# A change to a kernel

A Trainium2 kernel in raw Bass. Each change is traced through the code before it is run; then its result is given, and at the end why.

## The inputs

From the reference program:

~~~python
kernel_name = 'mk_vit_tower_cls_d1_tok_img768_r4_6041c1'
~~~

The reference program's inputs, by name, type and shape:

~~~text
x: float32 [32, 3, 112, 112]
cls_tok: float32 [1, 1, 192]
L0_tok_pl_w: float32 [192, 3, 16, 16]
L0_tok_pl_b: float32 [192]
L0_tok_pl_dw: float32 [192, 1, 3, 3]
L0_tok_pl_pw: float32 [192, 192, 1, 1]
L0_tok_pl_pwb: float32 [192]
L0_tok_pg_w1: float32 [192, 768, 1, 1]
L0_tok_pg_b1: float32 [192]
L0_tok_pg_dw: float32 [192, 1, 3, 3]
L0_tok_pg_pw: float32 [192, 192, 1, 1]
L0_tok_pg_pwb: float32 [192]
L0_tok_pg_w2: float32 [192, 192, 1, 1]
L0_tok_pg_b2: float32 [192]
L0_tok_alpha: float32 [1, 192, 1, 1]
L0_tok_f1_dw: float32 [192, 1, 3, 3]
L0_tok_f1_pw: float32 [192, 192, 1, 1]
L0_tok_f1_pwb: float32 [192]
L0_tok_f2_dw: float32 [192, 1, 3, 3]
L0_tok_f2_pw: float32 [192, 192, 1, 1]
L0_tok_f2_pwb: float32 [192]
L0_tok_f3_dw: float32 [192, 1, 3, 3]
L0_tok_f3_pw: float32 [192, 192, 1, 1]
L0_tok_f3_pwb: float32 [192]
L0_tok_ln_g: float32 [192]
L0_tok_ln_b: float32 [192]
L0_tok_cls: float32 [1, 1, 192]
L0_attn_w_qkv: float32 [192, 576]
L0_attn_w_out: float32 [192, 192]
L0_ffn_moe0_W1: float32 [192, 768]
L0_ffn_moe0_b1: float32 [768]
L0_ffn_moe0_W2: float32 [768, 192]
L0_ffn_moe0_b2: float32 [192]
L0_ffn_A1_W: float32 [5, 192, 768]
L0_ffn_A1_b: float32 [5, 768]
L0_ffn_A2_W: float32 [5, 768, 192]
L0_ffn_A2_b: float32 [5, 192]
L0_ffn_G_W: float32 [6, 192, 2]
L0_ffn_mids: int32 [64]
~~~

## The kernel

This version passes the check below. Parts that the changes do not touch are left out, as marked.

~~~python
from contextlib import ExitStack
import numpy as np
import concourse.bass as bass
from concourse import mybir
from concourse.alu_op_type import AluOpType as ALU
F32 = mybir.dt.float32
ACT = mybir.ActivationFunctionType
AXX = mybir.AxisListType.X
B, CIN, IMG, PATCH, D = 32, 3, 112, 16, 192
G = IMG // PATCH
NTOK = G * G
S = NTOK + 2
# ... lines 13 to 19 left out
HD = D // 2
NH, DH = 12, 16
HP = NH // 2
NG, GI = 8, 4
NT = B // 2
# ... lines 25 to 27 left out
HC = HID // 128
# ... lines 29 to 44 left out
def vit_tower(nc, x, plw, w1k, had, pww, vec, bcw, cst, wqk, wout, mw1, mw2, a1, a2, gw, out_main, out_cls, h2x):
    ctx = ExitStack()
    with ctx:
        def sb(name, cols, parts=128):
            return ctx.enter_context(nc.sbuf_tensor(name, [parts, cols], F32))
        def sem(name):
            return ctx.enter_context(nc.semaphore(name))
# ... lines 52 to 68 left out
        BC = sb("BC", 7 * D)
# ... lines 70 to 83 left out
        D3A = mixreg[:, 0:B * ROWS]
        D3P = mixreg[:, B * ROWS:B * ROWS + B // 2 * ROWS]
# ... lines 86 to 96 left out
        HE = [g2reg[:, i * HC * 2 * HD:(i + 1) * HC * 2 * HD].rearrange("p (c r n) -> p c r n", c=HC, r=2)
# ... lines 98 to 105 left out
        TOK = sb("TOK", 2 * 2 * 3 * B, HD)
# ... lines 107 to 109 left out
        EU = sb("EU", 4 * D, 96)
        ER = sb("ER", 4 * D, 96)
        GT = sb("GT", 64, 96)
# ... lines 113 to 125 left out
        BF3, LNG, LNB, MB2, EB3, EB4, EBK = (BC[:, i * D:(i + 1) * D] for i in range(7))
        def v(name, i=0):
            return V[:, VEC[name][0] + i:VEC[name][0] + i + 1]
        PSUM = ctx.enter_context(nc.psum_tensor("PSUM", [128, 8, 512], F32))
# ... lines 130 to 162 left out
        h2x_stored, hc_loaded, gate_done, gate_max, gate_exp, gate_dve = (
            sem("h2x_stored"), sem("hc_loaded"), sem("gate_done"), sem("gate_max"), sem("gate_exp"), sem("gate_dve"))
        e1_done, e1_read, e2_done, e_mix, cls_stored = (
            sem("e1_done"), sem("e1_read"), sem("e2_done"), sem("e_mix"), sem("cls_stored"))
# ... lines 167 to 194 left out
        def shifted(ap, dy, dx, inp):
            ys = slice(max(0, dy), G + min(0, dy)) if inp else slice(max(0, -dy), G - max(0, dy))
# ... lines 197 to 204 left out
        def bank(n, cols, parts=slice(0, 128)):
            return PSUM[parts, bank_of(n), 0:cols]
# ... lines 207 to 212 left out
        def _(sp):
# ... lines 214 to 235 left out
            with sp.Fori(0, NG - 1) as g:
# ... lines 237 to 241 left out
            for a in range(3):
                for r in range(2):
                    row = (2 * a + r - 2) % NCLS
                    sp.dma_start(HC2[B * a:B * a + B, r * D:(r + 1) * D], h2x[row, :, :, :].rearrange("e t c -> (e t) c")).then_inc(hc_loaded, 16)
            store(NG - 1)
            sp.wait_ge(e_mix, 8)
            sp.dma_start(out_cls, ER[:, 2 * D:4 * D]).then_inc(cls_stored, 16)
            sp.wait_ge(cls_stored, 16)
            sp.wait_ge(y_free, 16 * (NG + 1))
        @block.tensor
        def _(pe):
            def mm(out, lhsT, rhs, start, stop):
                return nc.tensor.matmul(out, lhsT, rhs, start=start, stop=stop)
# ... lines 255 to 259 left out
            def haar_weights():
                pe.wait_ge(ld_had, 32)
                for j, (m, c0, nco) in enumerate(((0, 0, 2), (0, 2, 1), (1, 0, 2), (1, 2, 1))):
                    for h in range(2):
                        last = mm(bank(j, nco * D), HAD[:, h, m * 128:(m + 1) * 128],
                                  W1K[:, h, c0:c0 + nco, :], h == 0, h == 1)
                    last.then_inc(acc_done, 1)
            def embed(c):
# ... lines 268 to 271 left out
                for j, w0 in enumerate((0, DA, 2 * DA)):
# ... lines 273 to 275 left out
                    for k in range(KC):
                        last = mm(bank(n + j, CT), WE[:, k, w0:w0 + 128], X[:, c, k, :], k == 0, k == KC - 1)
                    last.then_inc(acc_done, 1)
            def pointwise(layer, i):
# ... lines 280 to 282 left out
                if layer in ("loc", "g"):
                    pe.wait_ge(tap, taps_done(("dw", 2 * i + 1)))
                    b = ("loc", "g").index(layer)
                    half = slice(DB * b, DB * b + DB)
                    a_in = [DWA[:, b, 2 * i + j, :] for j in range(2)]
                    b_in = [(half, DWM[half, 2 * i + j, :]) for j in range(2)]
                else:
# ... lines 290 to 298 left out
                    b_in = [(slice(DB * j, DB * j + DB), src[DB * j:DB * j + DB, 4 + i, :]) for j in range(2)]
                for j in range(2):
                    free_bank(n + j)
                    half, rhs = b_in[j]
                    mm(bank(n + j, CT), wa[:, 0:DA], a_in[j], True, False)
                    mm(bank(n + j, CT), wb[half, 0:DA], rhs, False, True).then_inc(acc_done, 1)
                free_bank(n + 2)
                outs = [PSUM[DB * j:DB * j + DB, bank_of(n + 2), 0:CT] for j in range(2)]
                if layer in ("loc", "g"):
                    for j in range(2):
                        mm(outs[j], wa[:, DA:D], a_in[j], True, False)
                    for j in range(2):
                        half, rhs = b_in[j]
                        last = mm(outs[j], wb[half, DA:D], rhs, False, True)
                else:
                    mm(bank(n + 2, CT), wd, src[:, 4 + i, :], True, False)
                    for j in range(2):
                        last = mm(outs[j], wa[:, DA:D], a_in[j], False, True)
                last.then_inc(acc_done, 1)
            def depthwise(layer, i):
# ... lines 319 to 326 left out
                mm(acc, DG[:, layer - 1, 4, :], src, True, False)
                for j, (dy, dx) in enumerate(SHIFTS):
                    last = mm(shifted(acc, dy, dx, False), DG[:, layer - 1, (dy + 1) * 3 + dx + 1, :],
                              shifted(src, dy, dx, True), False, j == len(SHIFTS) - 1)
                last.then_inc(acc_done, 1)
            def f3_tiles(i, q):
# ... lines 333 to 338 left out
                for u in range(2):
                    t = 8 * i + 2 * q + u
                    half = slice(DB * (q // 2), DB * (q // 2) + DB)
                    at = (8 * i + 2 * (t % 4)) * ROWS
                    out = PSUM[:, bank_of(n + q), u * D:(u + 1) * D]
                    mm(out, D3A[:, 2 * t * ROWS:(2 * t + 2) * ROWS], wa, True, False)
                    last = mm(out, D3P[half, at:at + 2 * ROWS], wb[half, :], False, True)
# ... lines 346 to 362 left out
            def halves(n, cols):
                return PSUM[0:HD, n, 0:2 * cols].rearrange("p (k n) -> p k n", k=2)
# ... lines 365 to 379 left out
            def q_or_k(g, which):
# ... lines 381 to 384 left out
                for m in range(2):
                    for k in range(2):
                        last = mm(out[:, m, :], WQK[:, (k * 4 + which * 2 + m) * HD:(k * 4 + which * 2 + m + 1) * HD],
                                  XT[:, k * GI * S:(k + 1) * GI * S], k == 0, k == 1)
                last.then_inc((q_done, k_done)[which], 1)
            def kt(g):
# ... lines 391 to 393 left out
                for n in range(2):
                    for i in range(2):
                        for k in range(2):
                            last = nc.tensor.transpose(PSUM[:, 4 + n, i * D + k * HD:i * D + (k + 1) * HD],
                                                       KT2[:, k * GI + 2 * n + i, :, :], IDN[0:HD, 0:HD])
                    last.then_inc(kt_done, 1)
            def scores(g, u):
# ... lines 401 to 403 left out
                for k in range(2):
                    for e in range(2):
                        last = mm(PSUM[ROWS * e:ROWS * e + ROWS, 2 + k, 0:HP * S], QT[:, k, 2 * u + e, :],
                                  BD[:, k, 2 * u + e, :, :], True, True)
                last.then_inc(s_done, 1)
            def transpose_probs(g, u):
# ... lines 410 to 415 left out
                for a in range(HP):
                    last = nc.tensor.transpose(PSUM[:, 4 + a // 3, (a % 3) * 128:(a % 3 + 1) * 128],
                                               P[:, u, 2 * a:2 * a + 2, :], IDN)
                last.then_inc(pt_done, 1)
            def attend(g, u, ahead):
# ... lines 421 to 428 left out
                for a in range(HP):
                    for e in range(2):
                        last = mm(PSUM[ROWS * e:ROWS * e + ROWS, 0, a * 34:(a + 1) * 34],
                                  PT[:, a, ROWS * e:ROWS * e + ROWS], KV[:, 2 * u + e, 2 * a:2 * a + 2, :], True, True)
                last.then_inc(av_done, 1)
            def transpose_out(g, u, ahead):
# ... lines 435 to 438 left out
                for k in range(2):
                    last = nc.tensor.transpose(PSUM[0:HD, n, k * 128:(k + 1) * 128], OTOK[:, k * HD:(k + 1) * HD], IDN)
                last.then_inc(ot_done, 1)
            def project(g, u):
                wait(pe, ot_ready, times(g, 2, u + 1))
                if u == 1:
                    wait(pe, h2_ready, times(g, 2, 1))
                for k in range(2):
                    last = mm(PSUM[:, 1, 0:D], OT[:, k * 128:(k + 1) * 128], WOUT[:, k * D:(k + 1) * D], k == 0, k == 1)
                last.then_inc(proj_done, 1)
            def ffn_up(g, j):
                if j == 0:
                    wait(pe, x2_ready, times(g, 1, 1))
                    wait(pe, gelu_done, times(g, 3))
                elif j == 1:
                    wait(pe, y_ready, times(g, 1))
                else:
                    wait(pe, gelu_done, times(g, 3, 1))
                x2 = X2T[:, :].rearrange("p (k i j) -> p k i j", k=2, i=GI)
                for c in (2 * j, 2 * j + 1):
                    for k in range(2):
                        last = mm(PSUM[:, 6 + j % 2, (c % 2) * GI * NMAIN:(c % 2 + 1) * GI * NMAIN],
                                  MW1[:, k * HID + c * 128:k * HID + (c + 1) * 128], x2[:, k, :, 0:NMAIN],
                                  k == 0, k == 1)
                last.then_inc(f1_done, 1)
            def ffn_down(g, u):
                if u == 0:
                    wait(pe, gelu_done, times(g, 3, 3))
                for c in range(HC):
                    last = mm(PSUM[:, 7, u * D:(u + 1) * D], HIDT[:, c, 2 * u:2 * u + 2, :],
                              MW2[:, c * D:(c + 1) * D], c == 0, c == HC - 1)
                if u == 1:
                    last.then_inc(f2_done, 1)
            def body(g, ahead, ffn, down):
                scores(g, 0)
                if ahead:
                    t1(g + 1)
                if down:
                    ffn_down(g - 2, 1)
                if ffn:
                    t2(g - 1)
                else:
                    f3_tiles(NPAIR - 1, 0)
                scores(g, 1)
                if ahead:
                    q_or_k(g + 1, 0)
                if ffn:
                    ffn_up(g - 1, 0)
                    ffn_up(g - 1, 1)
                else:
                    f3_tiles(NPAIR - 1, 1)
                transpose_probs(g, 0)
                if ahead:
                    q_or_k(g + 1, 1)
                attend(g, 0, ahead)
                transpose_probs(g, 1)
                if ffn:
                    ffn_up(g - 1, 2)
                else:
                    f3_tiles(NPAIR - 1, 2)
                transpose_out(g, 0, ahead)
                attend(g, 1, ahead)
                if ahead:
                    kt(g + 1)
                project(g, 0)
                transpose_out(g, 1, ahead)
                if ffn:
                    ffn_down(g - 1, 0)
                else:
                    f3_tiles(NPAIR - 1, 3)
                project(g, 1)
            pe.wait_ge(ld_cst, 16)
            pe.wait_ge(ld_attn, 32)
            pe.wait_ge(ld_moe, 32)
            pe.wait_ge(acc_read, LAST)
            t1(0)
            q_or_k(0, 0)
            q_or_k(0, 1)
            kt(0)
            pe.wait_ge(pads_zero, 2)
            body(0, True, False, False)
            pe.wait_ge(acc_read, NUNITS)
            body(1, True, True, False)
            with pe.Fori(2, NG - 1) as g:
                body(g, True, True, True)
# ... lines 524 to 529 stand in the diff
            for r in range(2):
                for a in range(3):
                    for k in range(2):
# ... lines 533 to 540 stand in the diff
                nb = 1 + n if n < 5 else n - 4
                if n >= 5:
                    pe.wait_ge(e1_read, n - 4)
                for c in range(c0, c1):
                    for k in range(2):
                        rhs = TOKv[:, k, :, a, :] if a < 3 else TOKv[:, k, a - 3, :, :]
                        last = mm(PSUM[:, nb, (c - c0) * w:(c - c0 + 1) * w],
                                  A1[:, k, a, c * 128:(c + 1) * 128], rhs, k == 0, k == 1)
                last.then_inc(e1_done, 1)
                if n == 2:
                    ffn_down(NG - 1, 0)
                    ffn_down(NG - 1, 1)
            pe.wait_ge(ld_a2, 16)
            pe.wait_ge(e1_read, 3)
            a2v = A2[:, :].rearrange("p (c e n) -> p c e n", c=HC, e=NEXP)
            pe.wait_ge(gate_max, 1)
            for r in range(2):
                for c in range(HC):
                    last = mm(PSUM[0:96, 0, r * D:(r + 1) * D], HE[0][:, c, r, :], a2v[:, c, 3 + r, :], c == 0, c == HC - 1)
            last.then_inc(e2_done, 1)
            pe.wait_ge(e1_read, 7)
            for r in range(2):
                for c in range(HC):
# ... lines 564 to 570 stand in the diff
                act.wait_ge(acc_done, n + 1)
            def centre_taps(b):
                for src, dst, f in batch_units(b):
                    nc.scalar.activation(dst, src, ACT.Copy, scale=v(f, 4)).then_inc(centre, 1)
            def haar_evict():
                for j, (m, c0, nco) in enumerate(((0, 0, 2), (0, 2, 1), (1, 0, 2), (1, 2, 1))):
                    read(j)
                    src = bank(j, nco * D).rearrange("p (c o) -> p c o", o=D)
                    dst = WE[:, 2 * c0 + m:2 * (c0 + nco - 1) + m + 1:2, :]
                    nc.scalar.activation(dst[:, :, DA:2 * DA], src[:, :, 0:DA], ACT.Copy)
                    nc.scalar.activation(dst[:, :, 2 * DA + DB:], src[:, :, DA:D], ACT.Copy).then_inc(acc_read, 1)
            def embed_evict(c):
                n = first_unit[("e", c)]
                for j, (dst, bias) in enumerate(((GA[:, 0, c, :], "bias_loc"), (GA[:, 1, c, :], "bias_g"),
                                                 (GM[:, c, :], "bias_mixed"))):
                    read(n + j)
                    nc.scalar.activation(dst, bank(n + j, CT), ACT.Gelu, bias=v(bias)).then_inc(acc_read, 1)
                act.wait_ge(acc_read, n + 3)
                centre_taps(("dw", c))
            def pointwise_evict(layer, i):
                n = first_unit[(layer, i)]
                for j, u in enumerate(units_of_pair(i)):
                    part = "_P" if j == 2 else "_A"
                    p = (j == 2)
                    read(n + j)
                    src = bank(n + j, CT)
                    if layer == "loc":
                        nc.scalar.activation(LOC[:, u, :], src, ACT.Identity, bias=v("plb" + part))
                        if i == 0 and j == 0:
                            act.wait_ge(gate_step, 8)
                        nc.scalar.activation(LM[:, u, :], src, ACT.Identity, bias=TH[:, 8 + p:9 + p],
                                             scale=TH[:, 4 + p:5 + p]).then_inc(acc_read, 1)
                    elif layer == "g":
                        nc.scalar.activation(G2[:, u, :], src, ACT.Gelu, bias=v("pgb" + part)).then_inc(acc_read, 1)
                    elif layer == "w2":
                        nc.scalar.activation(CUR[:, u, :], src, ACT.Copy, scale=TH[:, 2 + p:3 + p]).then_inc(acc_read, 1)
                    else:
                        nc.scalar.activation(CUR[:, u, :], src, ACT.Relu, bias=v(layer + "b" + part)).then_inc(acc_read, 1)
            def by_image(src, dst):
                s = src.rearrange("p (t i) -> p i t", i=CI)
                d = dst.rearrange("p (i r) -> p i r", r=ROWS)
                nc.scalar.activation(d[:, :, 0:NMAIN], s[:, :, 4:NTOK], ACT.Copy)
                return nc.scalar.activation(d[:, :, NMAIN:NTOK], s[:, :, 0:4], ACT.Copy)
            def d3(i):
                act.wait_ge(tap, taps_done(("f3", i)))
                act.wait_ge(d3_zero, 1)
                for j in range(2):
                    c = 2 * i + j
                    by_image(TAP[:, c, :], D3A[:, c * CI * ROWS:(c + 1) * CI * ROWS]).then_inc(d3_ready, 1)
            def depthwise_evict(layer, i):
                n = first_unit[("p%d" % layer, i)]
                read(n)
                if layer == 3:
                    act.wait_ge(d3_zero, 1)
                    by_image(bank(n, CT), D3P[:, i * CI * ROWS:(i + 1) * CI * ROWS]).then_inc(acc_read, 1)
                else:
                    nc.scalar.activation(TAP[:, 4 + i, :], bank(n, CT), ACT.Copy).then_inc(acc_read, 1)
            def f3_evict(i, q):
                n = first_unit[("f3", i)] + q
                read(n)
                nc.scalar.activation(T3[:, (4 * i + q) * 2 * D:(4 * i + q + 1) * 2 * D], bank(n, 2 * D),
                                     ACT.Copy).then_inc(acc_read, 1)
            act.wait_ge(ld_vec, 16)
            a0 = VEC["alpha_A"][0]
            nc.scalar.activation(TH[:, 0:2], V[:, a0:a0 + 2], ACT.Tanh).then_inc(tanh_done, 1)
            act.wait_ge(ld_plw, 32)
            haar_evict()
            for c in range(NCH):
                embed_evict(c)
            for i in range(NPAIR):
                pointwise_evict("loc", i)
                pointwise_evict("g", i)
                pointwise_evict("w2", i)
                act.wait_ge(fused, nfused[("w2", i)])
                centre_taps(("f1", i))
            for i in range(NPAIR):
                if on_pe(("f1", i)):
                    depthwise_evict(1, i)
                pointwise_evict("f1", i)
                act.wait_ge(acc_read, first_unit[("f1", i)] + 3)
# ... lines 651 to 664 left out
            def halves(n, cols):
                return PSUM[0:HD, n, 0:2 * cols].rearrange("p (k n) -> p k n", k=2)
            def xt(g):
                wait(act, t1_done, times(g, 1, 1))
                src = PSUM[0:HD, 1, :].rearrange("p (m j) -> p m j", j=ROWS)
                wait(act, k_done, times(g, 1))
                nc.scalar.activation(XT[:, :].rearrange("p (m j) -> p m j", j=S), src[:, :, 0:S], ACT.Copy).then_inc(xt_ready, 1)
            def x2t(g):
# ... lines 673 to 675 left out
                nc.scalar.activation(X2T[:, :], PSUM[0:HD, 0, :], ACT.Copy).then_inc(x2_ready, 1)
            def qt(g):
                wait(act, q_done, times(g, 1, 1))
                wait(act, s_done, times(g, 2))
                nc.scalar.activation(QT[:, :, :, 0:S].rearrange("p k i j -> p (k i) j"),
                                     PSUM[0:HD, 0, 0:2 * GI * S].rearrange("p (m j) -> p m j", j=S), ACT.Copy).then_inc(q_ready, 1)
            def kt2(g):
                wait(act, k_done, times(g, 1, 1))
                wait(act, kt_done, times(g, 2))
                wait(act, bd_ready, times(g, 1))
                src = PSUM[0:HD, 1, 0:2 * GI * S].rearrange("p (m o j) -> p m o j", o=1, j=S)
                nc.scalar.activation(KT2[:, :, :, 0:S], src.to_broadcast([HD, 2 * GI, 2, S]), ACT.Copy).then_inc(k_ready, 1)
            def kv(g):
                for n in range(2):
                    wait(act, kt_done, times(g, 2, n + 1))
                    wait(act, av_done, times(g, 2))
                    for r in range(2):
                        half = slice(ROWS * r, ROWS * r + ROWS)
                        for i in range(2):
                            src = PSUM[half, 4 + n, i * D:(i + 1) * D].rearrange("p (a d) -> p a d", d=2 * DH)
                            dst = KV[half, 2 * n + i, r:NH:2, 0:DH]
                            last = nc.scalar.activation(dst, src[:, :, r * DH:(r + 1) * DH], ACT.Copy)
                    last.then_inc(kv_ready, 1)
            def exps(g, u):
                wait(act, d_ready, times(g, 2, u + 1))
                nc.scalar.activation(P[:, u, :, 0:S], P[:, u, :, 0:S], ACT.Exp, scale=SCALE).then_inc(p_ready, 1)
            def probs_lo(g, u):
                wait(act, pt_done, times(g, 2, u + 1))
                wait(act, av_done, times(g, 2, u))
                nc.scalar.activation(PT[:, 0:3, :].rearrange("p a i -> p (a i)"), PSUM[:, 4, 0:384], ACT.Copy).then_inc(pt_lo, 1)
            def ot(g, u):
                wait(act, ot_done, times(g, 2, u + 1))
                wait(act, proj_done, times(g, 2, u))
                nc.scalar.activation(OT[:, :], PSUM[0:HD, 1 - u, 0:256], ACT.Copy).then_inc(ot_ready, 1)
            def gelus(g, j):
                wait(act, f1_done, times(g, 3, j + 1))
                wait(act, f2_done, times(g, 1))
                for c in (2 * j, 2 * j + 1):
                    src = PSUM[:, 6 + j % 2, (c % 2) * GI * NMAIN:(c % 2 + 1) * GI * NMAIN].rearrange("p (i j) -> p i j", j=NMAIN)
                    last = nc.scalar.activation(HIDT[:, c, :, 0:NMAIN], src, ACT.Gelu, bias=v("moe_b1", c))
                last.then_inc(gelu_done, 1)
            def load_table(function):
                nc.scalar.activation(NIL[:, 1:2], NIL[:, 0:1], function)
            def body(g, ahead, ffn):
                if ahead:
                    xt(g + 1)
                exps(g, 0)
                if ffn:
                    x2t(g - 1)
                else:
                    f3_evict(NPAIR - 1, 0)
                if ahead:
                    qt(g + 1)
                exps(g, 1)
                load_table(ACT.Gelu)
                if not ffn:
                    f3_evict(NPAIR - 1, 1)
                probs_lo(g, 0)
                if ffn:
                    gelus(g - 1, 0)
                if ahead:
                    kt2(g + 1)
                if ffn:
                    gelus(g - 1, 1)
                probs_lo(g, 1)
                if ffn:
                    gelus(g - 1, 2)
                else:
                    f3_evict(NPAIR - 1, 2)
                ot(g, 0)
                load_table(ACT.Exp)
                if ahead:
                    kv(g + 1)
                ot(g, 1)
                if not ffn:
                    f3_evict(NPAIR - 1, 3)
            act.wait_ge(pads_zero, 2)
            xt(0)
            qt(0)
            kt2(0)
            d3(1)
            kv(0)
            body(0, True, False)
            body(1, True, True)
            with act.Fori(2, NG - 1) as g:
# ... lines 761 to 768 stand in the diff
                act.wait_ge(e1_done, n + 1)
                nb = 1 + n if n < 5 else n - 4
                w = 64 if a < 3 else 96
                for c in range(c0, c1):
                    src = PSUM[:, nb, (c - c0) * w:(c - c0 + 1) * w]
                    if a < 3:
                        src = src.rearrange("p (r n) -> p r n", r=2)
                        dst = HE[0][:, c, :, B * a:B * a + B]
                    else:
# ... lines 778 to 783 stand in the diff
            def step(ins):
                steps[0] += 1
                ins.then_inc(gate_step, 1)
                dve.wait_ge(gate_step, steps[0])
            dve.sem_inc(y_free, 16)
            dve.wait_ge(tanh_done, 1)
            dve.wait_ge(ld_vec, 16)
            p0, q0 = VEC["plb_A"][0], VEC["b2_A"][0]
            step(nc.vector.tensor_scalar(TH[:, 2:4], TH[:, 0:2], 1.0, 0.5, ALU.add, ALU.mult))
            step(nc.vector.tensor_scalar(TH[:, 4:6], TH[:, 2:4], -1.0, 1.0, ALU.mult, ALU.add))
            step(nc.vector.tensor_tensor(TH[:, 6:8], TH[:, 2:4], V[:, q0:q0 + 2], ALU.mult))
            step(nc.vector.tensor_tensor(TH[:, 8:10], TH[:, 4:6], V[:, p0:p0 + 2], ALU.mult))
            step(nc.vector.tensor_tensor(TH[:, 8:10], TH[:, 8:10], TH[:, 6:8], ALU.add))
            nc.vector.memset(NIL[:, 0:1], 0.0)
            step(nc.vector.memset(NEG[:, :], -0.5))
            step(nc.vector.tensor_copy(TH[:, 0:2], TH[:, 2:4]))
            step(nc.vector.tensor_copy(TH[:, 6:8], TH[:, 4:6]))
            def taps(b, j0=0, j1=len(SHIFTS)):
                units = batch_units(b)
                before = taps_done(b) - 8 * len(units)
                if j0 == 0:
                    dve.wait_ge(centre, centres_done(b))
                for j in range(j0, j1):
                    dy, dx = SHIFTS[j]
                    for i, (src, dst, f) in enumerate(units):
                        if j:
                            dve.wait_ge(tap, before + len(units) * (j - 1) + i + 1)
                        acc = shifted(dst, dy, dx, False)
                        nc.vector.scalar_tensor_tensor(out=acc, in0=shifted(src, dy, dx, True),
                                                       scalar=v(f, (dy + 1) * 3 + dx + 1), in1=acc,
                                                       op0=ALU.mult, op1=ALU.add).then_inc(tap, 1)
            def fuse(layer, i, other):
                n = first_unit[(layer, i)]
                for j, u in enumerate(units_of_pair(i)):
                    dve.wait_ge(acc_read, n + j + 1)
                    nc.vector.tensor_tensor(CUR[:, u, :], CUR[:, u, :], other[:, u, :], ALU.add).then_inc(fused, 1)
            for c in range(NCH):
                taps(("dw", c))
            for i in range(NPAIR):
                fuse("w2", i, LM)
                taps(("f1", i))
            for i in range(NPAIR):
                taps(("f2", i))
            fuse("f2", 0, LOC)
            taps(("f3", 0))
            fuse("f2", 1, LOC)
            def wait_bn(s, value):
                wait(dve, s, value)
                if not isinstance(value, int):
                    dve.sem_inc(passed, 1)
            def statistics(i, src, u):
                nc.vector.bn_stats(ST[:, (2 * i + u) * 6:(2 * i + u + 1) * 6], src).then_inc(stats[i], 1)
            def aggregate(i, u):
                return nc.vector.bn_aggr(MV[:, (2 * i + u) * 2:(2 * i + u + 1) * 2], ST[:, (2 * i + u) * 6:(2 * i + u + 1) * 6])
            def add_eps(i, u0, n):
                var = MV[:, (2 * i + u0) * 2:(2 * i + u0 + n) * 2].rearrange("p (u m) -> p u m", m=2)[:, :, 1]
                return nc.vector.tensor_scalar(VE[:, 2 * i + u0:2 * i + u0 + n], var, EPS, None, ALU.add)
            def mean(i, u):
                return MV[:, (2 * i + u) * 2:(2 * i + u) * 2 + 1]
            def both(row):
                return row.rearrange("p (o c) -> p o c", o=1).to_broadcast([128, 2, D])
            T3B2 = T3B.rearrange("p (u c) -> p u c", u=2)
            def tokens_a(g):
                t3 = T3[:, bass.ds(times(g, 2 * D), 2 * D)].rearrange("p (u c) -> p u c", u=2)
                nc.vector.tensor_tensor(T3B2, t3, both(BF3), ALU.add).then_inc(biased, 1)
                wait_bn(biased, times(g, 1, 1))
                for u in range(2):
                    statistics(0, T3B[:, u * D:(u + 1) * D], u)
                for u in range(2):
                    wait_bn(stats[0], times(g, 2, u + 1))
                    aggregate(0, u).then_inc(meanvar[0], 1)
                wait(dve, meanvar[0], times(g, 2, 2))
                add_eps(0, 0, 2).then_inc(var_eps[0], 1)
            def tokens_b(g):
                wait(dve, rstd_masked, times(g, 1, 1))
                for u in range(2):
                    nc.vector.tensor_scalar(T3B[:, u * D:(u + 1) * D], T3B[:, u * D:(u + 1) * D], mean(0, u),
                                            RS[:, 6 + u:7 + u], ALU.subtract, ALU.mult).then_inc(norm3, 1)
                wait(dve, norm3, times(g, 2, 2))
                nc.vector.tensor_tensor(T3B2, T3B2, both(LNG), ALU.mult).then_inc(scaled, 1)
                wait(dve, scaled, times(g, 1, 1))
                h = H[:, bass.ds(times(g, 2 * D), 2 * D)]
                nc.vector.tensor_tensor(h.rearrange("p (u c) -> p u c", u=2), T3B2, both(LNB), ALU.add).then_inc(h_ready, 1)
# ... lines 867 to 875 left out
            def tokens_d(g):
                wait(dve, rstd[1], times(g, 1, 1))
                wait(dve, t1_done, times(g, 1))
                for u in range(2):
                    nc.vector.tensor_scalar(XN[:, u * D:(u + 1) * D], H[:, bass.ds(times(g, 2 * D, u * D), D)], mean(1, u),
                                            RS[:, 2 + u:3 + u], ALU.subtract, ALU.mult).then_inc(xn_ready, 1)
# ... lines 882 to 886 left out
            def block_diagonal(g, k):
# ... lines 888 to 890 left out
                for h in range(HP):
                    last = nc.vector.tensor_scalar(BD[:, k, :, h, :], KT2[:, k * GI:(k + 1) * GI, 0, 0:S],
                                                   HMASK[:, h:h + 1], None, ALU.mult)
                if k == 1:
                    last.then_inc(bd_ready, 1)
            def minus_max(g, u):
                wait(dve, s_done, times(g, 2, u + 1))
                s = PSUM[:, 2:4, 0:HP * S].rearrange("p k (h j) -> p k h j", j=S)
# ... lines 899 to 906 left out
            def probs_hi(g, u):
                wait(dve, pt_done, times(g, 2, u + 1))
                wait(dve, av_done, times(g, 2, u))
                nc.vector.tensor_copy(PT[:, 3:6, :].rearrange("p a i -> p (a i)"), PSUM[:, 5, 0:384]).then_inc(pt_hi, 1)
            def normalise(g, u):
                wait(dve, av_done, times(g, 2, u + 1))
                av = PSUM[:, 0, 0:NH * 17].rearrange("p (h d) -> p h d", d=17)
                nc.vector.reciprocal(RD[:, :], av[:, :, DH]).then_inc(rden, 1)
                wait(dve, rden, times(g, 2, u + 1))
                wait(dve, ot_done, times(g, 2, u))
                r = RD[:, :].rearrange("p (h o) -> p h o", o=1).to_broadcast([128, NH, DH])
                nc.vector.tensor_tensor(OTOK[:, :].rearrange("p (h d) -> p h d", d=DH), av[:, :, 0:DH], r, ALU.mult).then_inc(o_ready, 1)
            def residual(g, u):
                wait(dve, proj_done, times(g, 2, u + 1))
                at = bass.ds(times(g, 2 * D, u * D), D)
                nc.vector.tensor_tensor(H2[:, at], PSUM[:, 1, 0:D], H[:, at], ALU.add).then_inc(h2_ready, 1)
                wait_bn(h2_ready, times(g, 2, u + 1))
                statistics(2, H2[:, at], u)
                wait_bn(stats[2], times(g, 2, u + 1))
                aggregate(2, u).then_inc(meanvar[2], 1)
                wait(dve, meanvar[2], times(g, 2, u + 1))
                add_eps(2, u, 1).then_inc(var_eps[2], 1)
            def norm2(g, u):
                wait(dve, rstd[2], times(g, 2, u + 1))
                wait(dve, t2_done, times(g, 1))
                at = bass.ds(times(g, 2 * D, u * D), D)
                nc.vector.tensor_scalar(XN2[:, u * D:(u + 1) * D], H2[:, at], mean(2, u), RS[:, 4 + u:5 + u],
                                        ALU.subtract, ALU.mult).then_inc(xn2_ready, 1)
            def ffn_out(g):
                wait(dve, f2_done, times(g, 1, 1))
                wait(dve, h2b_ready, times(g, 1, 1))
                wait(dve, y_free, times(g, 16, 16))
                nc.vector.tensor_tensor(Y, PSUM[:, 7, 0:2 * D], H2B[:, bass.ds(times(g, 2 * D), 2 * D)], ALU.add).then_inc(y_ready, 1)
            def body(g, two_ahead, ahead, out):
                minus_max(g, 0)
                if two_ahead:
                    tokens_a(g + 2)
                minus_max(g, 1)
                if out:
                    ffn_out(g - 2)
                if two_ahead:
                    tokens_b(g + 2)
                probs_hi(g, 0)
                if two_ahead:
                    tokens_c(g + 2)
                normalise(g, 0)
                probs_hi(g, 1)
                if ahead:
                    block_diagonal(g + 1, 0)
                normalise(g, 1)
                if ahead:
                    block_diagonal(g + 1, 1)
                if two_ahead:
                    tokens_d(g + 2)
                residual(g, 0)
                residual(g, 1)
                norm2(g, 0)
                norm2(g, 1)
            dve.wait_ge(ld_bc, 16)
            dve.wait_ge(ld_cst, 16)
            taps(("f3", 1))
            dve.wait_ge(acc_read, first_unit[("f3", 0)] + 2)
            tokens_a(0)
            tokens_b(0)
            tokens_c(0)
            tokens_a(1)
            tokens_d(0)
            tokens_b(1)
            tokens_c(1)
            dve.wait_ge(pads_zero, 2)
            block_diagonal(0, 0)
            block_diagonal(0, 1)
            tokens_d(1)
            body(0, True, True, False)
            body(1, True, True, False)
            dve.wait_ge(acc_read, NUNITS)
            with dve.Fori(2, NG - 2) as g:
                body(g, True, True, True)
            body(NG - 2, False, True, True)
            body(NG - 1, False, False, True)
            ffn_out(NG - 2)
            dve.wait_ge(gate_done, 1)
            lg = PSUM[0:96, 0, 0:4].rearrange("p (r n) -> p r n", r=2)
            def pairs(at):
                return GT[:, at:at + 4].rearrange("p (r n) -> p r n", r=2)
            def one(at):
                return GT[:, at:at + 2].rearrange("p (r o) -> p r o", o=1).to_broadcast([96, 2, 2])
# ... lines 994 to 999 stand in the diff
                chain[0] += 1
                ins.then_inc(gate_dve, 1)
                dve.wait_ge(gate_dve, chain[0])
            link(nc.vector.tensor_reduce(GT[:, 8:10], pairs(4), AXX, ALU.add))
            link(nc.vector.reciprocal(GT[:, 10:12], GT[:, 8:10]))
            link(nc.vector.tensor_tensor(pairs(12), pairs(4), one(10), ALU.mult))
            link(nc.vector.tensor_reduce(GT[:, 16:18], pairs(12), AXX, ALU.min))
            link(nc.vector.tensor_tensor(pairs(20), pairs(12), one(16), ALU.is_gt))
            link(nc.vector.tensor_tensor(pairs(24), pairs(20), pairs(12), ALU.mult))
            link(nc.vector.tensor_reduce(GT[:, 28:30], pairs(24), AXX, ALU.add))
# ... lines 1010 to 1033 stand in the diff
            gp.wait_ge(ld_vec, 16)
            gp.wait_ge(ld_cst, 16)
            for k, f in enumerate(("f1_P", "f2_P", "f3_P")):
                w = V[:, VEC[f][0]:VEC[f][0] + 9].rearrange("p (t o) -> p t o", o=1).to_broadcast([128, 9, 128])
                gp.tensor_tensor(DG[:, k, :, :], IDN.rearrange("p (o n) -> p o n", o=1).to_broadcast([128, 9, 128]), w,
                                 ALU.mult).then_inc(dg_ready, 1)
            gp.wait_ge(acc_done, first_unit[("g", 1)] + 3)
            gp.memset(mixreg[:, 0:(B + B // 2) * ROWS], 0.0).then_inc(d3_zero, 1)
            gp.wait_ge(acc_done, first_unit[("w2", 1)] + 3)
            gp.wait_ge(fused, 6)
            gp.memset(QT[:, :, :, S:ROWS], 0.0)
            gp.memset(KT2[:, :, :, S:ROWS], 0.0)
            gp.memset(P[:, :, :, S:ROWS], 0.0)
            gp.memset(HIDT[:, :, :, NMAIN:ROWS], 0.0)
            gp.memset(KV, 0.0).then_inc(consts, 1)
            gp.wait_ge(consts, 1)
            for r in range(2):
                gp.memset(KV[ROWS * r:ROWS * r + ROWS, :, r:NH:2, DH:DH + 1], 1.0).then_inc(pads_zero, 1)
                gp.wait_ge(pads_zero, r + 1)
            def power(i, at, n):
                return gp.tensor_tensor(RS[:, at:at + n], VE[:, 2 * i + at % 2:2 * i + at % 2 + n],
                                        NEG[:, :].to_broadcast([128, n]), ALU.pow)
            def norms(g):
                wait(gp, var_eps[0], times(g, 1, 1))
                power(0, 0, 2).then_inc(rstd[0], 1)
                wait(gp, rstd[0], times(g, 1, 1))
                gp.tensor_tensor(RS[:, 6:8], RS[:, 0:2], PMASK.to_broadcast([128, 2]), ALU.mult).then_inc(rstd_masked, 1)
                wait(gp, var_eps[1], times(g, 1, 1))
                power(1, 2, 2).then_inc(rstd[1], 1)
            def norm2(g):
                for u in range(2):
                    wait(gp, var_eps[2], times(g, 2, u + 1))
                    gp.tensor_tensor(RS[:, 4 + u:5 + u], VE[:, 4 + u:5 + u], NEG[:, :], ALU.pow).then_inc(rstd[2], 1)
                at = bass.ds(times(g, 2 * D), 2 * D)
                gp.tensor_tensor(H2B[:, at].rearrange("p (u c) -> p u c", u=2), H2[:, at].rearrange("p (u c) -> p u c", u=2),
                                 MB2.rearrange("p (o c) -> p o c", o=1).to_broadcast([128, 2, D]), ALU.add).then_inc(h2b_ready, 1)
            def class_tokens(g):
                wait(gp, x2_ready, times(g, 1, 1))
                x2 = X2T[:, :].rearrange("p (k u e j) -> p k u e j", k=2, u=2, e=2)
                for k in range(2):
                    for r in range(2):
                        for e in range(2):
                            dst = TOKv[:, k, r, :, bass.ds(times(g, 2, 16 * e), 2)]
                            gp.tensor_copy(dst[:, 1:3, :], x2[:, k, :, e, NMAIN + r:NMAIN + 4:2].rearrange("p u a -> p a u"))
                            last = gp.tensor_copy(dst[:, 0, :], x2[:, k, :, e, NTOK + r])
                last.then_inc(tok_ready, 1)
            gp.wait_ge(ld_cst, 16)
            gp.wait_ge(ld_bc, 16)
            gp.wait_ge(gate_step, 6)
            norms(0)
            norms(1)
            def body(g, ffn, two_ahead):
                if ffn:
                    class_tokens(g - 1)
                if two_ahead:
                    norms(g + 2)
                norm2(g)
            body(0, False, True)
            with gp.Fori(1, NG - 2) as g:
                body(g, True, True)
            body(NG - 2, True, False)
            body(NG - 1, True, False)
            class_tokens(NG - 1)
def _haar():
    y, x = np.meshgrid(np.arange(PATCH), np.arange(PATCH), indexing="ij")
    m = np.ones((PIX, PATCH, PATCH), np.float32)
    for band in range(PIX):
        for level in range(4):
            d = (band >> (2 * (3 - level))) & 3
            if d & 2:
                m[band] *= 1 - 2 * ((x >> level) & 1)
            if d & 1:
                m[band] *= 1 - 2 * ((y >> level) & 1)
    return (m / 16.0).reshape(PIX, PIX).astype(np.float32)
def kernel(**inputs):
    import concourse.bacc as bacc
    from concourse.bass_utils import run_bass_kernel_spmd as run
    a = {k: np.asarray(w) for k, w in inputs.items()}
    t = {k[len("L0_tok_"):]: w for k, w in a.items() if k.startswith("L0_tok_")}
    f = {k[len("L0_ffn_"):]: w for k, w in a.items() if k.startswith("L0_ffn_")}
# ... lines 1114 to 1152 left out
    ebk = np.concatenate([wide(f["A2_b"][k], B) for k in range(3)] + [z((128 - 3 * B, D), f32)])
# ... lines 1154 to 1180 left out
    main = np.asarray(r["out_main"]).reshape(2, ROWS, NT, D)[:, :NMAIN].transpose(2, 0, 1, 3).reshape(B, NMAIN, D)
    cls = np.asarray(r["out_cls"]).reshape(3, 2, NT, 2, D).transpose(2, 1, 0, 3, 4).reshape(B, NCLS, D)
    return np.concatenate([cls, main], 1)
~~~

## The check

Each version is built for the chip and then run in the instruction-level simulator with its race detector on. The run must end, and the outputs must be finite and agree with the reference within bounds. A version can fail by a data race, a semaphore race, a deadlock, NaN or inf, wrong values, a read of memory that it has not written, or a refusal by the build. The simulator fills memory that was never written with NaN and refuses most reads of bytes that still belong to an earlier tile.

## Change 1, to the kernel above

~~~diff
--- before.py
+++ after.py
@@ -524,6 +524,9 @@
             body(NG - 1, False, True, True)
             ffn_down(NG - 2, 1)
             t2(NG - 1)
+            ffn_up(NG - 1, 0)
+            ffn_up(NG - 1, 1)
+            ffn_up(NG - 1, 2)
             pe.wait_ge(tok_ready, NG)
             pe.wait_ge(ld_gw, 16)
             gwv = GW[:, :].rearrange("p (k r a n) -> p k r a n", k=2, r=2, a=3)
@@ -533,8 +536,6 @@
                         last = mm(PSUM[B * a:B * a + B, 0, 2 * r:2 * r + 2], TOKv[:, k, r, a, :], gwv[:, k, r, a, :],
                                   k == 0, k == 1)
             last.then_inc(gate_done, 1)
-            for j in range(3):
-                ffn_up(NG - 1, j)
             pe.wait_ge(ld_a1, 16)
             for n, (a, c0, c1) in enumerate(((0, 0, 6), (1, 0, 6), (2, 0, 6), (3, 0, 3), (3, 3, 6), (4, 0, 3), (4, 3, 6))):
                 w = 64 if a < 3 else 96
@@ -564,7 +565,7 @@
                     for a in range(3):
                         last = mm(PSUM[B * a:B * a + B, 3, r * D:(r + 1) * D], HE[1][:, c, r, B * a:B * a + B],
                                   a2v[:, c, a, :], c == 0, c == HC - 1)
-            last.then_inc(e2_done, 1)
+                last.then_inc(e2_done, 1)
         @block.scalar
         def _(act):
             def read(n, done=1):
@@ -761,8 +762,6 @@
                 body(g, True, True)
             body(NG - 1, False, True)
             x2t(NG - 1)
-            act.wait_ge(gate_max, 2)
-            nc.scalar.activation(GT[:, 4:8], GT[:, 4:8], ACT.Exp).then_inc(gate_exp, 1)
             for j in range(3):
                 gelus(NG - 1, j)
             for n, (a, c0, c1) in enumerate(((0, 0, 6), (1, 0, 6), (2, 0, 6), (3, 0, 3), (3, 3, 6), (4, 0, 3), (4, 3, 6))):
@@ -778,6 +777,8 @@
                         dst = HE[1][:, c, a - 3, :]
                     last = nc.scalar.activation(dst, src, ACT.Gelu, bias=v("exp_b1", a * HC + c))
                 last.then_inc(e1_read, 1)
+            act.wait_ge(gate_max, 2)
+            nc.scalar.activation(GT[:, 4:8], GT[:, 4:8], ACT.Exp).then_inc(gate_exp, 1)
         @block.vector
         def _(dve):
             steps = [0]
@@ -994,6 +995,7 @@
             nc.vector.tensor_reduce(GT[:, 0:2], lg, AXX, ALU.max).then_inc(gate_dve, 1)
             dve.wait_ge(gate_dve, 1)
             nc.vector.tensor_tensor(pairs(4), lg, one(0), ALU.subtract).then_inc(gate_max, 2)
+            ffn_out(NG - 1)
             dve.wait_ge(gate_exp, 1)
             chain = [1]
             def link(ins):
@@ -1010,24 +1012,24 @@
             link(nc.vector.tensor_scalar(GT[:, 30:32], GT[:, 28:30], 1e-6, None, ALU.max))
             link(nc.vector.reciprocal(GT[:, 32:34], GT[:, 30:32]))
             link(nc.vector.tensor_tensor(pairs(36), pairs(24), one(32), ALU.mult))
-            ffn_out(NG - 1)
-            dve.wait_ge(e2_done, 2)
+            dve.wait_ge(e2_done, 1)
+            for r in range(2):
+                cols = slice(r * D, (r + 1) * D)
+                nc.vector.tensor_tensor(EU[:, cols], PSUM[0:96, 0, cols], (EB3, EB4)[r][0:96, :], ALU.add).then_inc(e_mix, 1)
             dve.wait_ge(hc_loaded, 16 * NCLS)
             for r in range(2):
                 cols = slice(r * D, (r + 1) * D)
-                nc.vector.tensor_tensor(EU[:, cols], PSUM[0:96, 0, cols], (EB3, EB4)[r][0:96, :], ALU.add).then_inc(e_mix, 1)
-                nc.vector.tensor_tensor(EU[:, 2 * D + r * D:2 * D + (r + 1) * D], PSUM[0:96, 3, cols], EBK[0:96, :], ALU.add).then_inc(e_mix, 1)
-            for r in range(2):
-                cols = slice(r * D, (r + 1) * D)
-                dve.wait_ge(e_mix, 4)
+                dve.wait_ge(e_mix, 1 + r)
                 nc.vector.scalar_tensor_tensor(out=ER[:, cols], in0=EU[:, cols], scalar=GT[:, 36 + 2 * r:37 + 2 * r],
                                                in1=HC2[:, cols], op0=ALU.mult, op1=ALU.add).then_inc(e_mix, 1)
             for r in range(2):
                 cols = slice(r * D, (r + 1) * D)
-                dve.wait_ge(e_mix, 5 + r)
-                nc.vector.scalar_tensor_tensor(out=ER[:, 2 * D + r * D:2 * D + (r + 1) * D], in0=EU[:, 2 * D + r * D:2 * D + (r + 1) * D],
-                                               scalar=GT[:, 37 + 2 * r:38 + 2 * r], in1=ER[:, cols],
-                                               op0=ALU.mult, op1=ALU.add).then_inc(e_mix, 1)
+                second = slice((2 + r) * D, (3 + r) * D)
+                dve.wait_ge(e2_done, 2 + r)
+                nc.vector.tensor_tensor(EU[:, second], PSUM[0:96, 3, cols], EBK[0:96, :], ALU.add).then_inc(e_mix, 1)
+                dve.wait_ge(e_mix, 5 + 2 * r)
+                nc.vector.scalar_tensor_tensor(out=ER[:, second], in0=EU[:, second], scalar=GT[:, 37 + 2 * r:38 + 2 * r],
+                                               in1=ER[:, cols], op0=ALU.mult, op1=ALU.add).then_inc(e_mix, 1)
         @block.gpsimd
         def _(gp):
             gp.wait_ge(acc_done, first_unit[("e", NCH - 1)] + 3)
~~~

### Trace

1. The hunks in order.
- H1/H2 (PE): the three `ffn_up(NG - 1, j)` move from after the gate matmuls to directly after `t2(NG - 1)`. Banks 6 and 7; x2_ready, gelu_done, y_ready, f1_done.
- H3 (PE): `last.then_inc(e2_done, 1)` for bank 3 moves inside the r loop; e2_done ends at 3.
- H4/H5 (ACT): `wait_ge(gate_max, 2)` and the Exp on `GT[:, 4:8]` move behind the seven expert Gelu groups; gate_exp.
- H6 (DVE): `ffn_out(NG - 1)` moves ahead of `wait_ge(gate_exp, 1)`. Bank 7, f2_done, y_free, y_ready.
- H7 (DVE): the mixing is reordered. Banks 0 and 3, EU, ER, HC2; new waits on e2_done and e_mix.

2. H1/H2, waits of the moved block, with NG - 1 = 7. `times` is left out; its uses read as g·a + b. `ffn_up(7, 0)` needs x2_ready ≥ 8 and gelu_done ≥ 21. `ffn_up(7, 1)` needs y_ready ≥ 7 and `ffn_up(7, 2)` needs gelu_done ≥ 22. ACT runs `x2t(7)` and then `gelus(7, j)` on f1_done ≥ 22, 23, 24 and f2_done ≥ 7. The seventh f2_done comes from `ffn_down(NG - 2, 1)`, earlier on PE. The seventh y_ready comes from `ffn_out(NG - 2)`, which DVE issues before `wait_ge(gate_done, 1)`. None of these depends on the gate.

3. Can the gate matmuls overwrite bank 0 while `x2t(7)` reads `PSUM[0:HD, 0, :]`? `ffn_up(7, 0)` waits on x2_ready ≥ 8, attached to that copy, and `pe.wait_ge(tok_ready, NG)` still follows. The read is over before the gate writes.

4. Expert loop banks: n = 0..4 use nb = 1..5, and n = 5, 6 use banks 1, 2 after e1_read ≥ 1, 2. Banks 6 and 7 are not among them. After n = 2, `ffn_down(7, 0)` waits on gelu_done ≥ 24, raised by the last Gelu of `gelus(7, 2)`, later on ACT than the bank 7 reads of `gelus(7, 1)`. That guard is unchanged by the diff.

5. H4/H5. Did anything on ACT rely on the removed `gate_max` wait? `gelus` and the expert Gelus carry their own f1_done, f2_done and e1_done waits and touch neither GT nor bank 0. The Exp takes its wait along. PE keeps `pe.wait_ge(gate_max, 1)` before it overwrites bank 0; the single increment is +2, so that wait has one way to be met.

6. H6 with H5: is there a cycle? DVE order is now: gate_done, max, subtract (gate_max = 2), `ffn_out(7)`, gate_exp. `ffn_out(7)` needs f2_done ≥ 8 from `ffn_down(7, 1)`, which needs gelu_done ≥ 24 and no DVE step after the subtract. It needs h2b_ready ≥ 8 from GpSimd `norm2(7)`, and y_free ≥ 128 from the initial 16 plus seven stores. The body of `store` is left out; the eighth store is `store(NG - 1)`, after the HC2 loads on SP. ACT reaches the Exp after e1_read = 7, which needs only PE's e1_done 1..7. PE waits on neither gate_exp nor e_mix in the printed lines. Every wait can be met.

7. Bank 7 after H6: `ffn_out(7)` reads `PSUM[:, 7, 0:2 * D]` after f2_done ≥ 8, and no later printed matmul targets bank 7. Y is guarded by y_free as before.

8. H7, bank 0. e2_done = 1 comes from the last matmul of the `PSUM[0:96, 0, ...]` block, covering r = 0 and r = 1. The Trainium skill, TensorE: Matmul & The Clock Gate, states that matmuls start and end in program order, so one increment covers the block. PE then writes only bank 3. The two adds into `EU[:, 0:192]` and `EU[:, 192:384]` give e_mix 1 and 2, each with one PSUM input.

9. H7, second loop. Trip r = 0 waits on e_mix ≥ 1, reads `EU[:, 0:192]`, and gives 3. Trip r = 1 waits on e_mix ≥ 2, reads `EU[:, 192:384]`, and gives 4. `GT[:, 36:40]` is closed by the wait inside the last `link`. HC2 is closed by hc_loaded ≥ 16·NCLS; SP issues 3·2 = 6 loads, and both versions use this constant.

10. H7, third loop counts. Trip r = 0: the add gives 5; the wait is 5 + 0 = 5; the final op gives 6 and reads `ER[:, 0:192]`, written at count 3. Trip r = 1: the add gives 7, the wait is 7, the final op gives 8. SP's `wait_ge(e_mix, 8)` matches. All increments come from DVE. The scalars are columns 36, 38 and 37, 39 as before, so the arithmetic is the same.

11. H3 with H7, bank 3. PE after `pe.wait_ge(e1_read, 7)`:
- r = 0: HC·3 matmuls into `PSUM[32a:32a+32, 3, 0:192]`, bytes 0..767, then e2_done = 2.
- r = 1: with no wait in between, matmuls into `PSUM[32a:32a+32, 3, 192:384]`, bytes 768..1535 of the same 2 KiB bank, partitions 0..95, then e2_done = 3.
DVE at r = 0 waits on `e2_done, 2 + r` = 2 and reads `PSUM[0:96, 3, 0:192]`.

12. Does anything keep that DVE read apart from PE's r = 1 writes? The read waits only for the end of r = 0. PE's r = 1 loop waits on no semaphore that DVE raises; the diff shows the loop body, a matmul and the increment. Before the change `dve.wait_ge(e2_done, 2)` meant the end of both r trips. The columns are disjoint, but bank and quadrants 0, 1, 2 are shared. The Trainium skill, PSUM — Partial Sum Buffer, states that two engines on one bank and quadrant collide even at different addresses, with an error and wrong data for the reader, and that guards go by bank and quadrant. The pair is unordered.

13. Would timing hide it? DVE first needs gate_exp, the link chain and four mixing ops, so it may arrive after PE has ended r = 1. That is a matter of schedule: no wait on its path implies e2_done ≥ 3, since gate_exp and hc_loaded come from ACT and the loads. The r = 1 read waits for 3 and is ordered behind all PE writes.

14. Values in bank 3. The r = 1 start matmuls clear written-bits over the bank's quadrants, not data, and the r = 0 groups are complete by then. Columns 0..191 keep their sums, so no wrong value arises apart from the collision. No new operand, name or allocation appears.

15. Weighing. Steps 2 and 6 find no deadlock, and steps 8 to 10 find matching semaphore counts. One fault stands: the DVE read of bank 3 at e2_done ≥ 2 against PE's r = 1 matmuls into the same bank and quadrants. The missing order holds on every schedule, while actual overlap in time is only possible. The forecast is a PSUM bank conflict reported as a data race; the chance of a pass lies in a check that goes by bytes or by simulated overlap.

Verdict before the run: it fails with a data race (chance of passing: 17 in 100).

### Result

The version failed with a data race.

~~~text
PsumBankConflict: PSUM bank conflict (core 0): DVE READ(PSUM) and the earlier PE WRITE(PSUM) both use PSUM bank 3, partitions 0-31, and nothing orders them: the earlier instruction is PE instruction #1143 and engine DVE is only synchronized with PE instructions through #1133.
Prior Instruction I-1119 :  PE Matmult out=[dt.float32@PSUM_set+1728:[[4096, 32], [1, 192]]] in=[dt.float32@A2_set+2880:[[5760, 128], [1, 192]], dt.float32@g2reg_set+1824:[[2352, 128], [1, 32]]] start_tensor_calc=False stop_tensor_calc=False tile_size=(128, 32) tile_position=(0, 0) 
Current Instruction I-2632 : DVE TensorTensor wait:S[e2_done]>=2 out=[dt.float32@EU_set+384:[[768, 96], [1, 192]]] in=[dt.float32@PSUM_set+1536:[[4096, 96], [1, 192]], dt.float32@BC_set+1152:[[1344, 96], [1, 192]]] op=AluOpType.add  update:S[e_mix]++1
~~~

## Trying a fix

Step 12 found it: DVE's read at PSUM offset 1536, released by e2_done ≥ 2, and PE's unordered write at 1728 are the r = 0 and r = 1 halves of bank 3. The repair gives r = 1 its own bank, keeping the early r = 0 read that a wait for 3 would lose.

~~~diff
--- before.py
+++ after.py
@@ -564,5 +564,5 @@
                 for c in range(HC):
                     for a in range(3):
-                        last = mm(PSUM[B * a:B * a + B, 3, r * D:(r + 1) * D], HE[1][:, c, r, B * a:B * a + B],
+                        last = mm(PSUM[B * a:B * a + B, 3 + r, r * D:(r + 1) * D], HE[1][:, c, r, B * a:B * a + B],
                                   a2v[:, c, a, :], c == 0, c == HC - 1)
                 last.then_inc(e2_done, 1)
@@ -1027,5 +1027,5 @@
                 second = slice((2 + r) * D, (3 + r) * D)
                 dve.wait_ge(e2_done, 2 + r)
-                nc.vector.tensor_tensor(EU[:, second], PSUM[0:96, 3, cols], EBK[0:96, :], ALU.add).then_inc(e_mix, 1)
+                nc.vector.tensor_tensor(EU[:, second], PSUM[0:96, 3 + r, cols], EBK[0:96, :], ALU.add).then_inc(e_mix, 1)
                 dve.wait_ge(e_mix, 5 + 2 * r)
                 nc.vector.scalar_tensor_tensor(out=ER[:, second], in0=EU[:, second], scalar=GT[:, 37 + 2 * r:38 + 2 * r],
~~~

PE's r = 1 matmuls now write bank 4 while DVE reads bank 3, and DVE reads bank 4 only at e2_done ≥ 3. Bank 4 last held expert group n = 3, whose reads end before e1_read ≥ 7, already awaited by PE. No count or allocation changes. The remaining risk is a second fault behind the first, in the left-out store or HC2 lines; it weighs little. Chance of passing: 91 in 100.

The patched version passed the check.

The run confirms that the bank conflict is gone and that no second fault hid behind it in this check; the patched version was not run on a chip. The patch cures the fault: PE's r = 1 trip and DVE's r = 0 read no longer share a bank, with no added wait. The early read and the rest of the change stay. The price is bank 4, free by then.

## Why change 1 failed

The rule comes from the Trainium skill, PSUM — Partial Sum Buffer: two engines must not use one bank and quadrant at once, even at disjoint columns. When the two overlap in time, a chip raises a collision error and the reader mostly gets wrong data; near the edge of the overlap the data can be wrong with no error raised. Before the change the increment followed both trips, so the wait for 2 covered all of them.

The trace in hindsight. Steps 11 and 12 decided it, and they hold. One clause of step 14 is false: the diff does add a name, the slice `second`, which selects the same columns of EU and ER as before and has no part in the fault. The result settles the doubt of step 15 about a check by bytes: the report is by bank and partitions, although the columns are disjoint. Steps 2 and 6 rested on left-out lines, the definitions of `times` and `store`. The patched version keeps those waits and the e_mix counts of steps 8 to 10, and its run ended, which bears out those steps in the simulator.

To carry over. When a semaphore increment moves into a matmul loop so that a reader can start early, check which PSUM bank and quadrants the remaining trips write. Disjoint columns of one bank do not separate a TensorE write from a VectorE read.
